# A change to a kernel

A Trainium2 kernel in Tile. Each change is traced through the code before it is run; then its result is given, and at the end why.

## The inputs

From the reference program:

~~~python
kernel_name = 'mk_gnn_preln_d2_gnn_r8_11e7a7'
~~~

The reference program's inputs, by name, type and shape:

~~~text
x: float32 [6250, 128]
src: int32 [200000]
dst: int32 [200000]
edge_attr_4: float32 [200000, 4]
edge_attr_8: float32 [200000, 8]
L0_gnn_W1: float32 [128, 64]
L0_gnn_al1: float32 [4, 16]
L0_gnn_ar1: float32 [4, 16]
L0_gnn_b1: float32 [64]
L0_gnn_W2: float32 [64, 128]
L0_gnn_al2: float32 [1, 128]
L0_gnn_ar2: float32 [1, 128]
L0_gnn_b2: float32 [128]
L1_gnn_W_lin0_feat: float32 [32, 32]
L1_gnn_W_lin1_feat: float32 [32, 32]
L1_gnn_W_lin0_self: float32 [32, 32]
L1_gnn_W_lin1_self: float32 [32, 32]
L1_gnn_W_mlp1: float32 [8, 64]
L1_gnn_W_mlp2: float32 [64, 64]
L1_gnn_W_tp: float32 [4, 64, 32]
L1_gnn_Wf0: float32 [64, 32]
L1_gnn_Wf1: float32 [64, 32]
~~~

## The kernel

This version passes the check below. Parts that the changes do not touch are left out, as marked.

~~~python
import math
from collections import deque
from contextlib import ExitStack
import concourse.bass as bass
import concourse.tile as tile
from concourse import mybir
from concourse.bass import ds
from concourse.masks import make_identity
from concourse._compat import with_exitstack
F32 = mybir.dt.float32
BF16 = mybir.dt.bfloat16
F32R = mybir.dt.float32r
I32 = mybir.dt.int32
I16 = mybir.dt.int16
AF = mybir.ActivationFunctionType
OP = mybir.AluOpType
AX = mybir.AxisListType
SP = mybir.EngineType.SP
PSUM = bass.MemoryType.PSUM
DRAM = bass.MemoryType.DRAM
P = 128
SB = 8
GROUPS = ((0, 8), (8, 8), (16, 8), (24, 8), (32, 2))
K = 34
CAP = P * K
W = 2
WCAP = 128
WSEG = 160
# ... lines 29 to 37 stand in the diff
STEEP = 2.0 ** 60
SPREAD = 60.0
SLOPE = 0.2
EPS = 1e-5
# ... lines 42 to 48 stand in the diff
    NB = -(-N // P)
    FULL = N // P
    REST = N - FULL * P
    HD = W1.shape[1]
    H1, DH = al1.shape
    HID, MUL = Wtp.shape[1], Wtp.shape[2]
    NRAD = attr8.shape[1]
    NCHUNK = E // (GP * GK)
    assert NCHUNK * GP * GK == E and E >= CAP and E % (GP * SEG) == 0
    assert D == P and D == 4 * MUL and 2 * HID == P
    ROWT = E // GP
    NPR = SB // 2
    WB = P // W
    NSW = NB * WB
    NC = -(-NSW // P)
    NKEY = NB * W
    NQ = 4
# ... lines 66 to 72 stand in the diff
    const = ctx.enter_context(tc.tile_pool(name="const", bufs=1))
    dram = ctx.enter_context(tc.tile_pool(name="dram", bufs=1, space=DRAM))
    work = ctx.enter_context(tc.tile_pool(name="work", bufs=2))
    ps_acc = ctx.enter_context(tc.tile_pool(name="ps_acc", bufs=1, space=PSUM))
    ps_one = ExitStack()
# ... lines 78 to 83 stand in the diff
        return ps_sm.tile([P, 512], F32, tag="small", name="small")
    def quad():
        return small().rearrange("p (j c) -> p j c", j=4)
    def bank():
        return ps_bank.tile([P, 512], F32, tag="small" if ps_bank is ps_sm else "bank", name="bank")
    def whole():
        return ps_acc.tile([P, 512], F32, tag="acc", name="whole")
    ident = const.tile([P, P], F32, name="ident")
    make_identity(nc, ident)
    slot = slot_s = const.tile([P, P], F32, name="slot")
    nc.gpsimd.iota(slot, pattern=[[1, P]], base=0, channel_multiplier=0,
                   allow_small_or_imprecise_dtypes=True)
    starts = const.tile([P, NB + 1], F32, name="starts")
    nc.gpsimd.iota(starts, pattern=[[P, NB + 1]], base=0, channel_multiplier=0,
                   allow_small_or_imprecise_dtypes=True)
    own = const.tile([P, 1], F32, name="own")
    nc.gpsimd.iota(own, pattern=[[0, 1]], base=0, channel_multiplier=1,
                   allow_small_or_imprecise_dtypes=True)
    own_start = const.tile([P, 1], F32, name="own_start")
    nc.gpsimd.iota(own_start, pattern=[[0, 1]], base=0, channel_multiplier=P,
                   allow_small_or_imprecise_dtypes=True)
    own_w = const.tile([P, NC], F32, name="own_w")
    nc.gpsimd.iota(own_w, pattern=[[W * P, NC]], base=0, channel_multiplier=W,
                   allow_small_or_imprecise_dtypes=True)
    ones = const.tile([P, 1], F32, name="ones")
    nc.vector.memset(ones, 1.0)
    eps = const.tile([P, 1], F32, name="eps")
    nc.vector.memset(eps, EPS)
    def load_x():
        nc.vector.memset(xt[:, FULL, :], 0.0)
        for b in range(0, FULL, 8):
            n = min(8, FULL - b)
            (nc.scalar, nc.sync)[b // 8 % 2].dma_start(
                xt[:, b:b + n, :], x[b * P:(b + n) * P, :].rearrange("(b p) f -> p b f", p=P))
        nc.scalar.dma_start(xt[:REST, FULL, :], x[FULL * P:, :])
    mid = ctx.enter_context(tc.tile_pool(name="mid", bufs=1))
# ... lines 120 to 227 stand in the diff
            skip_runtime_bounds_check_because="first is clamped to this range where it is computed")
    srcw = pool.tile([P, NB, K], I32, name="srcw")
    dstw = pool.tile([P, NB, K], F32, name="dstw")
    raw_dst = {}
    def load_window(b):
        r = window_start(b)
        nc.sync.dma_start(srcw[:, b, :], src[ds(r, CAP)].rearrange("(p k) -> p k", p=P))
        raw_dst[b] = work.tile([P, K], I32, name="dsti", bufs=AHEAD)
        nc.sync.dma_start(raw_dst[b], dst[ds(r, CAP)].rearrange("(p k) -> p k", p=P))
    def shift_window(b):
# ... lines 238 to 245 stand in the diff
            for j in range(n):
                norm_stats(mv[:, j, :], b0 + j)
        sd = pool.tile([P, n], F32, name=f"sd{n}")
        nc.scalar.activation(sd, mv[:, :, 1], AF.Sqrt, bias=eps)
        scale = pool.tile([P, n], F32, name=f"scale{n}")
        nc.vector.reciprocal(scale, sd)
        bias = pool.tile([P, n], F32, name=f"bias{n}")
        nc.vector.scalar_tensor_tensor(bias, mv[:, :, 0], -1.0, scale, op0=OP.mult, op1=OP.mult)
        return scale, bias
    def transposed(srcs, rows, evict):
        ps = bank().rearrange("p (j c) -> p j c", j=4)
        for j, s in enumerate(srcs):
            nc.tensor.transpose(ps[:rows, j, :], s, ident)
        t = work.tile([P, 4, P], F32, name="transp")
        evict(t[:rows, :len(srcs), :], ps[:rows, :len(srcs), :])
        return t
    def gather(G, table, idx, n):
        for c in range(n):
            nc.gpsimd.indirect_dma_start(
                out=G[:, c, :], out_offset=None, in_=table,
                in_offset=bass.IndirectOffsetOnAxis(ap=idx[:, c:c + 1], axis=0))
# ... lines 267 to 311 left out
        pt = quad()
# ... lines 313 to 347 left out
        si = work.tile([P, GK], I32, name="si")
        di = work.tile([P, GK], I32, name="dgi")
# ... lines 350 to 362 left out
        ps = small()
# ... lines 364 to 370 left out
        nc.vector.tensor_scalar(wide, wide, SPREAD, None, op0=OP.is_gt)
# ... lines 372 to 376 left out
    def once_more(pool, gath, table, R, er, H, again, some, each, then):
# ... lines 378 to 380 left out
        base = pool.tile([P, 1], F32, name="base")
# ... lines 382 to 388 left out
        with tc.If(flag_of(some[0:1, 0:1]) > 0):
            with tc.For_i(0, NB, 1) as b:
                with tc.If(flag_of(again[0:1, ds(b, 1)]) > 0):
# ... lines 392 to 401 left out
                    with tc.For_i(0, NCHUNK, 1) as i:
                        si, di = load_chunk(i)
# ... lines 404 to 418 left out
    def shares(fin, g, acc, n, H):
# ... lines 420 to 423 left out
        nc.vector.tensor_tensor(g.rearrange("p n (h d) -> p n h d", h=H),
                                acc[:, :, :HD].rearrange("p n (h d) -> p n h d", h=H),
                                inv[:, :n, :, None].to_broadcast([P, n, H, d]), op=OP.mult)
    def rows_of(table, b0, n):
        return table[b0 * P:(b0 + n) * P, :].rearrange("(b p) f -> p b f", p=P)
    ext1 = const.tile([D, HD + 2 * H1], F32, name="ext1")
    w1t = transposed([w1_sb], HD, nc.vector.tensor_copy)
    ps = small()
# ... lines 432 to 445 stand in the diff
    table2 = dram.tile([NB * P, R2], F32, name="table2")
    table3 = dram.tile([NB * P, D], F32, name="table3")
    xtd = dram.tile([NB * P, D], F32, name="xtd")
    counts = [dram.tile([NQ, P, NB * QN], BF16, name=f"counts{b}") for b in range(NB)]
    rhs2d = dram.tile([P, NB, 2, C2], BF16, name="rhs2d")
    er2 = mid.tile([P, NB, 1], F32, name="er2")
# ... lines 452 to 454 left out
    slot_k = pool.tile([P, P, 2], BF16, name="slot_k")
    nc.gpsimd.iota(slot_k, pattern=[[1, P], [0, 2]], base=0, channel_multiplier=0,
                   allow_small_or_imprecise_dtypes=True)
    slot_b = pool.tile([P, P], BF16, name="slot_b")
    nc.gpsimd.iota(slot_b, pattern=[[1, P]], base=0, channel_multiplier=0,
                   allow_small_or_imprecise_dtypes=True)
# ... lines 461 to 526 stand in the diff
    ps_dn = ps_one.enter_context(tc.tile_pool(name="ps_dn", bufs=1, space=PSUM))
    slots = ps_one.enter_context(tc.tile_pool(name="ps_slots", bufs=1, space=PSUM)).tile([P, 512], F32, name="slots")
    nc.vector.tensor_copy(slots[:, :P], slot_k.rearrange("p k j -> p (k j)").bitcast(F32))
    nc.vector.tensor_copy(slots[:, P:P + P // 2], slot_b.bitcast(F32))
    slot_k = slots[:, :P].bitcast(BF16).rearrange("p (k j) -> p k j", j=2)
    slot = slots[:, P:P + P // 2].bitcast(BF16)
    b1_sb = const.tile([P, HD], F32, name="b1_sb")
# ... lines 534 to 564 stand in the diff
    HW = 4 * C1 + 1
    rhs1 = [dram.tile([P, NB, HW], BF16, name=f"rhs1{q}") for q in range(H1 // 2)]
    deg1 = pool.tile([P, DENSE1], F32, name="deg1")
    def fill_rhs1(b0, n):
        t = dn.tile([P, HS, R1], F32, tag="some", name="t1c", bufs=1)
        nc.sync.dma_start(t[:, :n], rows_of(table1, b0, n))
        for q in range(H1 // 2):
            x = dn.tile([P, HS, 2, 2, DH + 1], F32, name="x1", bufs=1)
            for j in range(2):
                for h in range(2):
                    g = 2 * q + h
                    xh = x[:, :n, h, j if h == 0 else 1 - j]
                    ex = t[:, :n, HD + (1 + j) * H1 + g:HD + (1 + j) * H1 + g + 1]
                    nc.vector.tensor_tensor(xh[..., :DH], t[:, :n, g * DH:(g + 1) * DH], ex.to_broadcast([P, n, DH]),
                                            op=OP.mult)
                    nc.vector.tensor_copy(xh[..., DH:], ex)
            r = dn.tile([P, HS, HW], BF16, name="rc")
            nc.vector.memset(r[:, :, 2 * C1:2 * C1 + 1], 1.0)
            for h in range(2):
                rh = r[:, :n, h * (2 * C1 + 1):h * (2 * C1 + 1) + 2 * C1].rearrange("p b (f s) -> p b f s", s=3)
                xh = x[:, :n, h].rearrange("p b j d -> p b (j d)")
                nc.scalar.copy(rh[..., 0], xh)
                nc.vector.tensor_tensor(xh, xh, rh[..., 0], op=OP.subtract)
                nc.scalar.copy(rh[..., 1], xh)
# ... lines 589 to 612 stand in the diff
        fetched[c] = run
# ... lines 614 to 620 stand in the diff
        nc.vector.tensor_scalar(key, di, own_w[:, c:c + 1], None, op0=OP.subtract)
        nc.vector.scalar_tensor_tensor(far, key, -1.0, key, op0=OP.add, op1=OP.mult)
        nc.vector.scalar_tensor_tensor(key, hi, float(W), key, op0=OP.mult, op1=OP.add)
        nc.vector.scalar_tensor_tensor(key, far, 1e4, key, op0=OP.mult, op1=OP.add)
        nc.vector.tensor_scalar(hi, si, P - 1, None, op0=OP.bitwise_and)
        lo = far
        nc.vector.tensor_copy(lo, hi)
        m = min(P, NSW - c * P)
        ps = quad()
        for j, v in enumerate((lo, key)):
            nc.tensor.transpose(ps[:, j, :m], v[:m, :], ident[:m, :m])
        t = cut.tile([P, 2, P], BF16, name="turned", bufs=2)
        nc.scalar.copy(t[:, :, :m], ps[:, :2, :m])
        return t
    gath = one.enter_context(tc.tile_pool(name="gath", bufs=6))
    build = one.enter_context(tc.tile_pool(name="build", bufs=2))
    written = set()
    def count(b, quarter):
# ... lines 639 to 642 left out
        for j, (o, m) in enumerate(((lo, P), (ky, NKEY))):
            shape = [P, WQ // 2, m, 2]
# ... lines 645 to 672 left out
        ps = small()
        for j in range(n):
            nc.tensor.matmul(ps[:, 2 * j:2 * j + 2], gt[:HD, j, :], ext2, start=True, stop=True)
        ps = ps[:, :2 * n].rearrange("p (b j) -> p b j", j=2)
        bs = ds(b0, n)
# ... lines 678 to 684 left out
        el = fin.tile([P, 4, 1], F32, name="elc")
# ... lines 686 to 703 left out
        ps = small()
# ... lines 705 to 713 left out
    def dense1():
# ... lines 715 to 726 left out
        for b0, q in passes:
# ... lines 728 to 744 left out
                    up = pool.tile([P, LONG], BF16, tag="row", name="up1", bufs=3)[:, :HS * 4 * P].rearrange(
                        "p (h a) -> p h a", h=HS)
# ... lines 747 to 765 left out
            def end(b0=b0, q=q, sums=sums, total=total):
# ... lines 767 to 772 left out
                for k in range(4):
# ... lines 774 to 777 left out
                    for h in range(2):
                        c = h * (C1 + 1)
                        nc.vector.tensor_reduce(s2[:, k, h], turned[:, 0, c:c + C1].rearrange("p (f s) -> p f s", s=3),
                                                axis=AX.X, op=OP.add)
                    nc.vector.tensor_reduce(v[:, k].rearrange("p h j d -> p h (j d)"),
                                            turned[:, 1:3, :2 * C1].rearrange("p h (f s) -> p h f s", s=3),
                                            axis=AX.X, op=OP.add)
                    if q == 0:
                        nc.vector.tensor_copy(deg1[:, b0 - NG + k:b0 - NG + k + 1], turned[:, 0, C1:C1 + 1])
                for h in range(2):
# ... lines 788 to 790 left out
                    for j in range(2):
                        nc.vector.tensor_tensor(vh[j], vh[j],
                                                pq[:, b0:b0 + 4, j * H1 + g:j * H1 + g + 1].to_broadcast([P, 4, DH + 1]),
                                                op=OP.mult)
                    nc.vector.tensor_add(total[:, :, g * DH:(g + 1) * DH], vh[0][..., :DH], vh[1][..., :DH])
                    nc.vector.tensor_add(total[:, :, HD + g:HD + g + 1], vh[0][..., DH:], vh[1][..., DH:])
                if q == H1 // 2 - 1:
                    finish1(b0, 4, total)
            yield [end]
    split = NG // (P // WB) * (P // WB)
    order = [*range(split, NB), *range(split)]
# ... lines 802 to 808 stand in the diff
    late, kept1 = deque(), {}
    def step(new):
        while late:
            late.popleft()()
        late.extend(new)
    def counting(cb, quarter):
        c = chunks.index(cb * WB // P) + 1
        if quarter == 0 and c < NC and chunks[c] not in tables:
            tables[chunks[c]] = cut_windows(chunks[c])
# ... lines 818 to 820 left out
    def attending(b, s, n, oht):
# ... lines 822 to 827 left out
        def end():
            if b % 4 == 0:
                kept1["sums"] = fin.tile([P, 4, HD + H1], F32, name="sums1", bufs=2)
            acc, sums = kept1["acc"], kept1["sums"]
            nc.scalar.copy(sums[:, b % 4, :], acc[:, :HD + H1])
            nc.vector.tensor_add(sums[:, b % 4, :], sums[:, b % 4, :], acc[:, HD + H1:])
            if b % 4 == 3 or b == NG - 1:
                finish1(b // 4 * 4, b % 4 + 1, sums[:, :b % 4 + 1, :])
        scatter = attend(G, dstw[:, b, s:s + n], n, oht[:, s:s + n, :], pq3[:, b].rearrange("p j s -> p (j s)"), H1,
                         acc_of, s == 0, s + n == K)
# ... lines 838 to 851 stand in the diff
            shift_window(b + AHEAD - 1)
        oht = node_hot(low)
        for q, (s, n) in enumerate(GROUPS):
# ... lines 855 to 874 stand in the diff
                if more:
                    step(next(behind, []))
                    more -= 1
                if todo and len(todo) >= more // 2:
                    step(counting(*todo.popleft()))
# ... lines 880 to 882 left out
    for b in range(NG + AHEAD - 1, NB):
# ... lines 884 to 896 left out
    xt = ctx.enter_context(tc.tile_pool(name="xt", bufs=1)).tile([P, NB, D], F32, name="xt")
    tiles = ctx.enter_context(tc.tile_pool(name="tiles", bufs=1))
# ... lines 899 to 905 left out
        raw = dstc.bitcast(I32)
# ... lines 907 to 922 left out
        ps = small()
# ... lines 924 to 938 left out
    with tc.tile_pool(name="att2", bufs=1) as pool, tc.tile_pool(name="dense", bufs=2) as dense, \
# ... lines 940 to 989 left out
        for b0 in range(0, NB, 2):
# ... lines 991 to 1029 left out
            for k in range(n):
                b = b0 + k
                nc.vector.tensor_reduce(parts[:, k], acc[:, k, :, :3 * R2].rearrange("p j (s f) -> p j f s", s=3),
                                        axis=AX.X, op=OP.add)
# ... lines 1034 to 1044 left out
        def all2():
            load_inputs()
            for b0 in range(0, NB, 4):
                deque(finish2(b0, min(4, NB - b0)), 0)
        def keep2(b, tot):
            nc.vector.tensor_copy(acc2[:, ds(b, 1), :], tot)
        once_more(pool, dense, table2, R2, er2, 1, again, some, keep2, all2)
    cw = ctx.enter_context(tc.tile_pool(name="cw", bufs=2))
    ps_two.close()
    ps_big = ctx.enter_context(tc.tile_pool(name="ps_big3", bufs=2, space=PSUM))
    ps_kept = ctx.enter_context(tc.tile_pool(name="ps_kept", bufs=1, space=PSUM))
# ... lines 1056 to 1062 stand in the diff
    nc.scalar.activation(wo_sb[:, :, MUL:].rearrange("p h (u i) -> p h i u", i=3),
                         wf_sb[:, :, MUL:].rearrange("p h (i u) -> p h i u", i=3), AF.Copy, scale=sin)
    def hidden(n, a8t):
        npr = min(n, NPR)
        rows = NRAD if n <= NPR else 2 * NRAD
        x = a8t[:rows]
        for j, (w, size) in enumerate(((wm1_sb[:rows], NRAD), (wm2_sb, HID))):
            ph = ps_kept.tile([P, 4 * P], F32, tag="layer", name="layer")[:, :npr * P]
            keep(nc.tensor.matmul(ph, w, x[:, :npr * P], start=True, stop=True))
# ... lines 1072 to 1076 left out
    def weigh(n, hid, pw):
        for j in range(min(n, NPR)):
            for c in range(j, n, NPR):
                half = slice(c // NPR * HID, (c // NPR + 1) * HID)
# ... lines 1081 to 1098 left out
        w1 = cw.tile([P, SB, MUL], F32, name="w1", bufs=1)
# ... lines 1100 to 1135 left out
        ps = yield
# ... lines 1137 to 1141 left out
        ps = yield
# ... lines 1143 to 1149 left out
    with tc.tile_pool(name="conv", bufs=1) as pool, tc.tile_pool(name="gath3", bufs=6) as gath:
# ... lines 1151 to 1154 left out
        def close(c):
            a = cw.tile([P, 2, 2 * D], F32, name="acc3")
            keep(nc.scalar.copy(a.rearrange("p s f -> p (s f)"), state["acc"]))
            state["sums"] = [a[:, j] for j in range(2)]
            xb = cw.tile([P, D], F32, name="xb")
            nc.sync.dma_start(xb, xtd[ds(first_node(c), P), :])
            ending = finish3(state["sums"], xb, out[ds(first_node(c), P), :])
            next(ending)
            todo.extend([ending, ending])
# ... lines 1164 to 1212 left out
        for _ in range(3):
            next(second, None)
        oh = hots(0)
        rows = fetch(0)
# ... lines 1217 to 1245 left out
        base = pool.tile([P, 1], F32, name="base")
# ... lines 1247 to 1286 left out
_NAMES = ['x', 'src', 'dst', 'edge_attr_4', 'edge_attr_8',
# ... lines 1288 to 1290 left out
def kernel(**inputs):
# ... lines 1292 to 1295 left out
    arrays, args = {}, []
    for name in _NAMES:
        a = np.ascontiguousarray(inputs[name])
        arrays[f"in_{name}"] = a
        args.append(nc.dram_tensor(f"in_{name}", a.shape, mybir.dt.from_np(a.dtype), kind="ExternalInput").ap())
    src, dst, attr4, attr8 = [np.asarray(arrays[f"in_{name}"]) for name in _NAMES[1:5]]
    shape = tuple(np.asarray(inputs['x']).shape)
    e = src.shape[0]
    n_tiles = -(-e // P)
    def in_tiles(a, fill):
        a = np.concatenate([a, np.full((n_tiles * P - e,) + a.shape[1:], fill, a.dtype)])
# ... lines 1307 to 1315 stand in the diff
        gnn_kernel(tc, *args)
    r = run_bass_kernel_spmd(nc, [arrays], core_ids=[0])
    return r.results[0]["out_x"]
~~~

## The check

Each version is built for the chip and then run in the instruction-level simulator with its race detector on. The run must end, and the outputs must be finite and agree with the reference within bounds. A version can fail by a data race, a semaphore race, a deadlock, NaN or inf, wrong values, a read of memory that it has not written, or a refusal by the build. The simulator fills memory that was never written with NaN and refuses most reads of bytes that still belong to an earlier tile. Tile gives a tile its slot at its first write; tiles of one tag take their slots in the order in which the code first writes them, while other ready work may be reordered; a deadlock over slots is found when the kernel is built.

## Change 1, to the kernel above

~~~diff
--- before.py
+++ after.py
@@ -29,9 +29,8 @@
 WSTEP = 16
 HS = 7
 CT, LT = 24, 40
-LAG = 3
 AHEAD = 4
-DENSE1, LAG_D = 16, 7
+DENSE1, LAG_D, AFTER, AFTER_D = 16, 4, 3, 20
 GP, GK, GSB = 125, 16, 4
 SEG = 40
 FAR = 1.0e30
@@ -42,7 +41,8 @@
 @with_exitstack
 def gnn_kernel(ctx: ExitStack, tc: tile.TileContext, x, src, dst, attr4, attr8,
                W1, al1, ar1, b1, W2, al2, ar2, b2,
-               Wl0, Wl1, Ws0, Ws1, Wm1, Wm2, Wtp, Wf0, Wf1, src_t, dst_t, attr4_t, attr8_t, out):
+               Wl0, Wl1, Ws0, Ws1, Wm1, Wm2, Wtp, Wf0, Wf1, src_t, dst_t, attr4_t, attr8_t, runs,
+               a1_w, a2_w, lin_w, wm1_w, wm2_w, wtp_w, wf_w, out):
     nc = tc.nc
     N, D = x.shape
     E = src.shape[0]
@@ -66,7 +66,8 @@
     QN = P // NQ
     WQ, WBANK = WB // NQ, 4
     assert W == 2 and WCAP == P and WQ % WBANK == 0 and WBANK * NKEY <= 512
-    NROW = (E - WCAP) // WSTEP + 1
+    NROW = runs.shape[0]
+    assert NROW == (E - WCAP) // WSTEP + 1
     NT = src_t.shape[1]
     NCH = -(-NT // CT)
     assert NB % HS == 0 and ROWT % WSEG == 0 and REST and HD == P // 2 and (E - WCAP) % WSTEP == 0
@@ -78,6 +79,7 @@
     ps_sm = ps_one.enter_context(tc.tile_pool(name="ps_sm", bufs=2, space=PSUM))
     ps_pre = ExitStack()
     ps_bank = ps_pre.enter_context(tc.tile_pool(name="ps_bank", bufs=2, space=PSUM))
+    keep = tc.keep_in_program_order
     def big():
         return ps_big.tile([P, 8, P], F32, tag="big", name="big")
     def small():
@@ -120,108 +122,124 @@
     gen = ctx.enter_context(tc.tile_pool(name="gen", bufs=1))
     one = ExitStack()
     pool = one.enter_context(tc.tile_pool(name="att1", bufs=1))
-    fin = one.enter_context(tc.tile_pool(name="fin1", bufs=1))
-    aw = one.enter_context(tc.tile_pool(name="aw", bufs=2))
     seek = ExitStack()
     pre = seek.enter_context(tc.tile_pool(name="pre1", bufs=1))
     xt = pre.tile([P, NB, D], F32, name="xt0")
-    df = seek.enter_context(tc.tile_pool(name="df", bufs=1)).tile([GP, ROWT + 1], F32, name="df")
-    listed = ExitStack()
-    find = listed.enter_context(tc.tile_pool(name="find", bufs=1))
-    both = []
-    for name, v in (("di", dst), ("si", src)):
-        t = find.tile([GP, ROWT + WCAP], I32, name=name)
-        nc.vector.memset(t[:, ROWT:], NB * P)
-        rows = v.rearrange("(p t) -> p t", p=GP)
-        nc.sync.dma_start(t[:, :ROWT], rows)
-        nc.sync.dma_start(t[:GP - 1, ROWT:], rows[1:, :WCAP])
-        both.insert(0, t)
+    find = seek.enter_context(tc.tile_pool(name="find", bufs=1))
+    di = find.tile([GP, ROWT + 1], I32, name="di")
+    nc.vector.memset(di[:, ROWT:], NB * P)
+    rows = dst.rearrange("(p t) -> p t", p=GP)
+    nc.sync.dma_start(di[:, :ROWT], rows)
+    nc.sync.dma_start(di[:GP - 1, ROWT:], rows[1:, :1])
+    def load_weights(*pairs):
+        tiles = []
+        for name, w in pairs:
+            tiles.append(const.tile(list(w.shape), F32, name=name))
+            nc.sync.dma_start(tiles[-1], w)
+        return tiles
     w1_sb = const.tile([D, HD], F32, name="w1_sb")
     nc.scalar.dma_start(w1_sb, W1)
+    a1_sb = const.tile([HD, 2 * H1], F32, name="a1_sb")
+    nc.scalar.dma_start(a1_sb, a1_w)
     load_x()
-    w2_sb = const.tile([HD, D], F32, name="w2_sb")
-    nc.scalar.dma_start(w2_sb, W2)
-    a1_sb = const.tile([HD, 2 * H1], F32, name="a1_sb")
-    nc.vector.memset(a1_sb, 0.0)
-    for j, a in ((0, al1), (1, ar1)):
-        for h in range(H1):
-            nc.scalar.dma_start(a1_sb[h * DH:(h + 1) * DH, j * H1 + h:j * H1 + h + 1],
-                                a[h:h + 1, :].rearrange("o d -> d o"))
-    a2_sb = const.tile([D, 2], F32, name="a2_sb")
-    for j, a in ((0, al2), (1, ar2)):
-        nc.scalar.dma_start(a2_sb[:, j:j + 1], a.rearrange("o d -> d o"))
     first_i = const.tile([1, NB], I32, name="first_i")
     over = const.tile([1, NB], F32, name="over")
     falls_at_all = const.tile([1, NB], F32, name="falls_at_all")
     n_edges = const.tile([1, NB], F32, name="n_edges")
     wfirst = const.tile([P, NC], I32, name="wfirst")
-    runs = dram.tile([NROW, 2, WCAP], I16, name="runs")
-    di = both[1]
-    nc.vector.tensor_copy(df, di[:, :ROWT + 1])
-    falls = find.tile([GP, ROWT], F32, tag="row", name="falls")
-    nc.vector.tensor_tensor(falls, df[:, :ROWT], df[:, 1:], op=OP.is_gt)
-    fall = find.tile([GP, 1], F32, name="fall")
-    nc.vector.tensor_reduce(fall, falls, axis=AX.X, op=OP.max)
+    wstarts = find.tile([GP, NC * P], I16, name="wstarts")
+    nc.gpsimd.iota(wstarts, pattern=[[W, NC * P]], base=0, channel_multiplier=0,
+                   allow_small_or_imprecise_dtypes=True)
+    ones_b = find.tile([GP, 1], BF16, name="ones_b")
+    nc.vector.memset(ones_b, 1.0)
+    df = find.tile([GP, ROWT + 1], F32, name="df")
+    dlow = dram.tile([E], BF16, name="dlow")
+    wseg = pool.tile([P, NC], F32, name="wseg")
+    wseg_i = pool.tile([P, NC], I32, name="wseg_i")
+    NSEG = ROWT // WSEG
+    ps_seek = ps_pre.enter_context(tc.tile_pool(name="ps_seek", bufs=1, space=PSUM))
+    pcount = ps_seek.tile([P, 512], F32, name="pcount")
+    def segments(i0, i1):
+        for i in range(i0, i1):
+            below = find.tile([GP, NC * P], BF16, name="belowc", bufs=2)
+            keep(nc.vector.tensor_scalar(below, wstarts, df[:, i * WSEG:i * WSEG + 1], None, op0=OP.is_gt))
+            for c in range(NC):
+                keep(nc.tensor.matmul(pcount[:, c:c + 1], below[:, c * P:(c + 1) * P], ones_b, start=i + c == 0,
+                                      stop=i == NSEG - 1 and c == NC - 1))
+    def window_segments():
+        keep(nc.vector.tensor_scalar(wseg, pcount[:, :NC], -1.0, 0.0, op0=OP.add, op1=OP.max))
+        keep(nc.vector.tensor_copy(wseg_i, wseg))
+    NQS = NC // 5
+    assert NC % NQS == 0
+    wparts = {}
+    wfound = pool.tile([P, NC], F32, name="wfound")
+    def fetch_parts(q):
+        part = find.tile([P, NQS, WSEG], I32, name="wpart_i", bufs=2)
+        for j in range(NQS):
+            nc.gpsimd.indirect_dma_start(
+                out=part[:, j, :], out_offset=None, in_=dst.rearrange("(s t) -> s t", t=WSEG),
+                in_offset=bass.IndirectOffsetOnAxis(ap=wseg_i[:, q * NQS + j:q * NQS + j + 1], axis=0))
+        wparts[q] = part
+    def count_parts(q):
+        less = find.tile([P, NQS, WSEG], F32, name="wpart")
+        cs = slice(q * NQS, (q + 1) * NQS)
+        keep(nc.vector.tensor_tensor(less, wparts.pop(q), own_w[:, cs, None].to_broadcast([P, NQS, WSEG]), op=OP.is_lt))
+        keep(nc.vector.tensor_reduce(wfound[:, cs], less, axis=AX.X, op=OP.add))
+    def window_rows():
+        keep(nc.vector.scalar_tensor_tensor(wfound, wseg, float(WSEG), wfound, op0=OP.mult, op1=OP.add))
+        keep(nc.vector.tensor_scalar(wfound, wfound, float(E - WCAP), None, op0=OP.min))
+        keep(nc.vector.tensor_copy(wfirst, wfound))
+        keep(nc.vector.tensor_scalar(wfirst, wfirst, WSTEP.bit_length() - 1, None, op0=OP.logical_shift_right))
     NS = ROWT // SEG
-    below = find.tile([GP, NB + 1, NS], F32, name="below")
-    nc.vector.tensor_tensor(below, df[:, 0:ROWT:SEG][:, None, :].to_broadcast([GP, NB + 1, NS]),
-                            starts[:GP, :, None].to_broadcast([GP, NB + 1, NS]), op=OP.is_lt)
     nbelow = find.tile([GP, NB + 1], F32, name="nbelow")
-    nc.vector.tensor_reduce(nbelow, below, axis=AX.X, op=OP.add)
-    ps = small()
-    nc.tensor.matmul(ps[:NB + 1, 0:1], nbelow, ones[:GP], start=True, stop=True)
-    nc.tensor.matmul(ps[:NB + 1, 1:2], fall.to_broadcast([GP, NB + 1]), ones[:GP], start=True, stop=True)
     seg = find.tile([NB + 1, 1], F32, name="seg")
-    nc.vector.tensor_scalar(seg, ps[:NB + 1, 0:1], -1.0, 0.0, op0=OP.add, op1=OP.max)
-    seg_i = find.tile([NB + 1, 1], I32, name="seg_i")
-    nc.vector.tensor_copy(seg_i, seg)
+    found = find.tile([NB + 1, 2], F32, name="found")
     part_i = find.tile([NB + 1, SEG], I32, name="part_i")
-    nc.gpsimd.indirect_dma_start(
-        out=part_i, out_offset=None, in_=dst.rearrange("(s t) -> s t", t=SEG),
-        in_offset=bass.IndirectOffsetOnAxis(ap=seg_i[:, 0:1], axis=0))
-    part = find.tile([NB + 1, SEG], F32, name="part")
-    nc.vector.tensor_copy(part, part_i)
-    nc.vector.tensor_scalar(part, part, own_start[:NB + 1], None, op0=OP.is_lt)
-    found = find.tile([NB + 1, 2], F32, name="found")
-    nc.vector.tensor_reduce(found[:, 1:2], part, axis=AX.X, op=OP.add)
-    nc.vector.scalar_tensor_tensor(found[:, 0:1], seg, float(SEG), found[:, 1:2], op0=OP.mult, op1=OP.add)
-    nc.vector.tensor_copy(found[:, 1:2], ps[:NB + 1, 1:2])
-    pr = small()
-    for j in range(2):
-        nc.tensor.matmul(pr[:1, j * P:j * P + NB + 1], found[:, j:j + 1], ident[:NB + 1, :NB + 1],
-                         start=True, stop=True)
-    ends = find.tile([1, 2, NB + 1], F32, name="ends")
-    nc.vector.tensor_copy(ends, pr[:1, :2 * P].rearrange("o (j b) -> o j b", j=2)[:, :, :NB + 1])
-    first = find.tile([1, NB], F32, name="first")
-    nc.vector.tensor_scalar(first, ends[:, 0, :NB], float(E - CAP), None, op0=OP.min)
-    nc.vector.tensor_copy(first_i, first)
-    nc.vector.tensor_sub(over, ends[:, 0, 1:], first)
-    nc.vector.tensor_scalar(over, over, float(CAP), None, op0=OP.is_gt)
-    nc.vector.tensor_scalar(falls_at_all, ends[:, 1, :NB], 0.5, None, op0=OP.is_gt)
-    nc.vector.tensor_tensor(over, over, falls_at_all, op=OP.max)
-    nc.vector.tensor_sub(n_edges, ends[:, 0, 1:], ends[:, 0, :NB])
-    raws = []
-    LONG = max(ROWT + WCAP, HS * 4 * P)
-    for t in both:
-        raw = pool.tile([P, LONG], BF16, tag="row", name="raw", bufs=3)[:GP, :ROWT + WCAP].bitcast(I16)
-        nc.scalar.copy(raw, t)
-        raws.append(raw)
-    low_i = find.tile([GP, ROWT], I32, tag="row", name="low_i")
-    nc.vector.tensor_scalar(low_i, di[:, :ROWT], P - 1, None, op0=OP.bitwise_and)
-    low = find.tile([GP, ROWT], BF16, name="low")
-    nc.vector.tensor_copy(low, low_i)
-    dlow = dram.tile([E], BF16, name="dlow")
-    nc.sync.dma_start(dlow.rearrange("(p t) -> p t", p=GP), low)
-    listed.close()
-    def write_runs(i, n):
-        per = ROWT // WSTEP
-        j, i, n = i * 2 // n, i % (n // 2), n // 2
-        ends = [(GP - 1) * i // n, (GP - 1) * (i + 1) // n]
-        for p0, p1, m in [(*ends, per)] + [(GP - 1, GP, NROW - (GP - 1) * per)] * (i == n - 1):
-            a = raws[j][p0:p1, :]
-            nc.scalar.dma_start(
-                runs[p0 * per:p0 * per + (p1 - p0) * m, j, :].rearrange("(p r) t -> p r t", r=m),
-                bass.AP(tensor=a.tensor, offset=a.offset, ap=[a.ap[0], [WSTEP, m], [1, WCAP]]))
+    def block_segments():
+        below = find.tile([GP, NB + 1, NS], F32, name="below")
+        keep(nc.vector.tensor_tensor(below, df[:, 0:ROWT:SEG][:, None, :].to_broadcast([GP, NB + 1, NS]),
+                                     starts[:GP, :, None].to_broadcast([GP, NB + 1, NS]), op=OP.is_lt))
+        keep(nc.vector.tensor_reduce(nbelow, below, axis=AX.X, op=OP.add))
+        ps = small()
+        keep(nc.tensor.matmul(ps[:NB + 1, 0:1], nbelow, ones[:GP], start=True, stop=True))
+        keep(nc.vector.tensor_scalar(seg, ps[:NB + 1, 0:1], -1.0, 0.0, op0=OP.add, op1=OP.max))
+        seg_i = find.tile([NB + 1, 1], I32, name="seg_i")
+        keep(nc.vector.tensor_copy(seg_i, seg))
+        nc.gpsimd.indirect_dma_start(
+            out=part_i, out_offset=None, in_=dst.rearrange("(s t) -> s t", t=SEG),
+            in_offset=bass.IndirectOffsetOnAxis(ap=seg_i[:, 0:1], axis=0))
+    def block_firsts():
+        part = find.tile([NB + 1, SEG], F32, name="part")
+        keep(nc.vector.tensor_copy(part, part_i))
+        keep(nc.vector.tensor_scalar(part, part, own_start[:NB + 1], None, op0=OP.is_lt))
+        keep(nc.vector.tensor_reduce(found[:, 1:2], part, axis=AX.X, op=OP.add))
+        keep(nc.vector.scalar_tensor_tensor(found[:, 0:1], seg, float(SEG), found[:, 1:2], op0=OP.mult, op1=OP.add))
+        pr = small()
+        keep(nc.tensor.matmul(pr[:1, :NB + 1], found[:, 0:1], ident[:NB + 1, :NB + 1], start=True, stop=True))
+        ends = find.tile([1, NB + 1], F32, name="ends")
+        keep(nc.vector.tensor_copy(ends, pr[:1, :NB + 1]))
+        first = find.tile([1, NB], F32, name="first")
+        keep(nc.vector.tensor_scalar(first, ends[:, :NB], float(E - CAP), None, op0=OP.min))
+        keep(nc.vector.tensor_copy(first_i, first))
+        keep(nc.vector.tensor_sub(over, ends[:, 1:], first))
+        keep(nc.vector.tensor_scalar(over, over, float(CAP), None, op0=OP.is_gt))
+        keep(nc.vector.tensor_sub(n_edges, ends[:, 1:], ends[:, :NB]))
+    def find_falls():
+        falls = find.tile([GP, ROWT], F32, name="falls")
+        nc.vector.tensor_tensor(falls, df[:, :ROWT], df[:, 1:], op=OP.is_gt)
+        fall = find.tile([GP, 1], F32, name="fall")
+        nc.vector.tensor_reduce(fall, falls, axis=AX.X, op=OP.max)
+        ps = small()
+        nc.tensor.matmul(ps[:1, :NB], ones[:GP], fall.to_broadcast([GP, NB]), start=True, stop=True)
+        nc.vector.tensor_scalar(falls_at_all, ps[:1, :NB], 0.5, None, op0=OP.is_gt)
+        nc.vector.tensor_tensor(over, over, falls_at_all, op=OP.max)
+    def low_parts():
+        low_i = find.tile([GP, ROWT], I32, name="low_i")
+        keep(nc.vector.tensor_scalar(low_i, di[:, :ROWT], P - 1, None, op0=OP.bitwise_and))
+        low = find.tile([GP, ROWT], BF16, name="low")
+        keep(nc.scalar.copy(low, low_i))
+        nc.sync.dma_start(dlow.rearrange("(p t) -> p t", p=GP), low)
+    LONG = HS * 4 * P
     def window_start(b):
         return nc.values_load(
             first_i[0:1, b:b + 1], engines=[SP], min_val=0, max_val=E - CAP,
@@ -238,8 +256,8 @@
         nc.vector.tensor_scalar(dstw[:, b, :], raw_dst.pop(b), -float(b * P), None, op0=OP.add)
     def norm_stats(mv, b):
         st = work.tile([P, 6], F32, name="bnst")
-        nc.vector.bn_stats(st, xt[:, b, :])
-        nc.vector.bn_aggr(mv, st)
+        keep(nc.vector.bn_stats(st, xt[:, b, :]))
+        keep(nc.vector.bn_aggr(mv, st))
     def norm_coefs(pool, b0, n, mv=None):
         if mv is None:
             mv = pool.tile([P, n, 2], F32, name=f"mv{n}")
@@ -432,14 +450,6 @@
     nc.tensor.matmul(ps[:D, :2 * H1], w1t[:HD, 0, :], a1_sb, start=True, stop=True)
     nc.vector.tensor_copy(ext1[:, :HD], w1_sb)
     nc.vector.tensor_copy(ext1[:, HD:], ps[:D, :2 * H1])
-    pw = small()
-    nc.tensor.transpose(pw[:D, :HD], w2_sb, ident[:HD, :HD])
-    w2t = work.tile([D, HD], F32, name="w2t")
-    nc.vector.tensor_copy(w2t, pw[:D, :HD])
-    ps = small()
-    nc.tensor.matmul(ps[:HD, :2], w2t, a2_sb, start=True, stop=True)
-    ext2 = const.tile([HD, 2], F32, name="ext2")
-    nc.vector.tensor_copy(ext2, ps[:HD, :2])
     R1, R2 = HD + 3 * H1, HD + 1
     C2 = 3 * R2 + 1
     table1 = dram.tile([NB * P, R1], F32, name="table1")
@@ -461,66 +471,132 @@
     pq3 = pool.tile([P, NB, 2 * H1, 3], BF16, name="pq3")
     er1 = pool.tile([P, NB, H1], F32, name="er1")
     t1 = pre.tile([P, NB, R1], F32, name="t1")
-    H0 = NB // 8 * 4
-    mv = pre.tile([P, NB - H0, 2], F32, name="mv")
     el = pre.tile([P, NB, H1], F32, name="el")
-    written = deque((H0 // 2 // 4 * 4, H0, (H0 + NB) // 8 * 4, NB))
-    b_out = 0
-    scale, bias = norm_coefs(pre, 0, H0)
-    co = [(scale[:, j:j + 1], bias[:, j:j + 1]) for j in range(H0)]
-    for b0 in range(0, NB, 4):
+    def coefs(b0, n, mv):
+        sd = pre.tile([P, n], F32, name=f"sd{b0}")
+        keep(nc.scalar.activation(sd, mv[:, :, 1], AF.Sqrt, bias=eps))
+        yield
+        scale = pre.tile([P, n], F32, name=f"scale{b0}")
+        keep(nc.vector.reciprocal(scale, sd))
+        bias = pre.tile([P, n], F32, name=f"bias{b0}")
+        keep(nc.vector.scalar_tensor_tensor(bias, mv[:, :, 0], -1.0, scale, op0=OP.mult, op1=OP.mult))
+        for j in range(n):
+            co[b0 + j] = scale[:, j:j + 1], bias[:, j:j + 1]
+    def stats(i):
+        b0, n = 8 * i, 8 if i < NB // 8 - 1 else NB - 8 * i
+        mv = pre.tile([P, n, 2], F32, name=f"mv{i}")
+        for j in range(n):
+            norm_stats(mv[:, j, :], b0 + j)
+        c = coefs(b0, n, mv)
+        next(c)
+        return c
+    co = {}
+    w = HD + 2 * H1
+    def features(b0):
         bs = range(b0, min(b0 + 4, NB))
         hs = []
         for b in bs:
-            h = work.tile([P, D], F32, name="h", bufs=4)
-            nc.scalar.activation(h, xt[:, b, :], AF.Relu, bias=co[b][1], scale=co[b][0])
+            h = pre.tile([P, D], F32, name="hp", bufs=8)
+            keep(nc.scalar.activation(h, xt[:, b, :], AF.Relu, bias=co[b][1], scale=co[b][0]))
             hs.append(h)
-        if b0 < H0:
-            for j in range((NB - H0) * b0 // H0, (NB - H0) * (b0 + 4) // H0):
-                norm_stats(mv[:, j, :], H0 + j)
-        if b0 + 4 == H0:
-            scale, bias = norm_coefs(pre, H0, NB - H0, mv)
-            co += [(scale[:, j:j + 1], bias[:, j:j + 1]) for j in range(NB - H0)]
-        ht = transposed(hs, D, nc.vector.tensor_copy)
+        yield
+        pt = bank().rearrange("p (j c) -> p j c", j=4)
+        for j, h in enumerate(hs):
+            keep(nc.tensor.transpose(pt[:, j, :], h, ident))
+        yield
+        ht = work.tile([P, 4, P], F32, name="transp")
+        keep(nc.scalar.copy(ht[:, :len(hs), :], pt[:, :len(hs), :]))
+        yield
         ps = small()
-        w = HD + 2 * H1
         for j in range(len(bs)):
-            nc.tensor.matmul(ps[:, j * w:(j + 1) * w], ht[:, j, :], ext1, start=True, stop=True)
+            keep(nc.tensor.matmul(ps[:, j * w:(j + 1) * w], ht[:, j, :], ext1, start=True, stop=True))
+        yield
         ps = ps[:, :len(bs) * w].rearrange("p (b f) -> p b f", f=w)
-        nc.scalar.copy(t1[:, b0:b0 + len(bs), :HD + H1], ps[:, :, :HD + H1])
-        nc.vector.tensor_copy(er1[:, b0:b0 + len(bs), :], ps[:, :, HD + H1:])
-        while written and H0 <= b0 + 4 and written[0] <= b0 + len(bs):
-            c = slice(b_out, written.popleft())
-            nc.vector.tensor_scalar(el[:, c], t1[:, c, HD:HD + H1], SPREAD, -SPREAD, op0=OP.min, op1=OP.max)
-            nc.scalar.activation(t1[:, c, HD + H1:HD + 2 * H1], el[:, c], AF.Exp)
-            nc.scalar.activation(t1[:, c, HD + 2 * H1:], el[:, c], AF.Exp, scale=SLOPE)
-            nc.sync.dma_start(rows_of(table1, c.start, c.stop - c.start), t1[:, c])
-            b_out = c.stop
+        keep(nc.scalar.copy(t1[:, b0:b0 + len(bs), :HD + H1], ps[:, :, :HD + H1]))
+        keep(nc.vector.tensor_copy(er1[:, b0:b0 + len(bs), :], ps[:, :, HD + H1:]))
+        yield
+    def write_table(b0, b1):
+        c = slice(b0, b1)
+        keep(nc.vector.tensor_scalar(el[:, c], t1[:, c, HD:HD + H1], SPREAD, -SPREAD, op0=OP.min, op1=OP.max))
+        keep(nc.scalar.activation(t1[:, c, HD + H1:HD + 2 * H1], el[:, c], AF.Exp))
+        keep(nc.scalar.activation(t1[:, c, HD + 2 * H1:], el[:, c], AF.Exp, scale=SLOPE))
+        nc.sync.dma_start(rows_of(table1, b0, b1 - b0), t1[:, c])
+    gens = [features(b0) for b0 in range(0, NB, 4)]
+    def through(k):
+        for d in range(5):
+            if 0 <= k - d < len(gens):
+                next(gens[k - d])
+    c0 = stats(0)
+    keep(nc.vector.tensor_copy(df, di))
+    deque(c0, 0)
+    c1 = stats(1)
+    through(0)
+    segments(0, 1)
+    through(1)
+    deque(c1, 0)
+    segments(1, 5)
+    c2 = stats(2)
+    through(2)
+    through(3)
+    segments(5, 6)
+    deque(c2, 0)
+    segments(6, NSEG)
+    window_segments()
+    for q in range(2):
+        fetch_parts(q)
+    c3 = stats(3)
+    through(4)
+    through(5)
+    block_segments()
+    deque(c3, 0)
+    c4 = stats(4)
+    through(6)
+    through(7)
+    block_firsts()
+    deque(c4, 0)
+    c5 = stats(5)
+    through(8)
+    count_parts(0)
+    fetch_parts(2)
+    deque(c5, 0)
+    low_parts()
+    write_table(0, 24)
+    through(9)
+    through(10)
+    count_parts(1)
+    fetch_parts(3)
+    through(11)
+    through(12)
+    count_parts(2)
+    fetch_parts(4)
+    through(13)
+    write_table(24, 40)
+    through(14)
+    through(15)
+    through(16)
+    write_table(40, NB)
     pq = pool.tile([P, NB, 2 * H1], F32, name="pq")
     node_factors(pq, er1, H1)
     split3(pre, pq3, pq, [P, NB, 2 * H1])
+    for q in range(3, 5):
+        count_parts(q)
+    window_rows()
     sel1 = pool.tile([P, NB, H1], F32, name="sel1")
     nc.vector.tensor_scalar(sel1, t1[:, :, HD:HD + H1], STEEP, None, op0=OP.mult)
     wide1 = widely(pool, t1[:, :, HD:HD + H1])
-    find = seek.enter_context(tc.tile_pool(name="wfind", bufs=1))
-    wstarts = find.tile([GP, NC * P], I16, name="wstarts")
-    nc.gpsimd.iota(wstarts, pattern=[[W, NC * P]], base=0, channel_multiplier=0,
-                   allow_small_or_imprecise_dtypes=True)
-    ones_b = find.tile([GP, 1], BF16, name="ones_b")
-    nc.vector.memset(ones_b, 1.0)
-    NS = ROWT // WSEG
+    find_falls()
+    w2_sb, a2_sb = load_weights(("w2_sb", W2), ("a2_sb", a2_w))
+    pw = small()
+    nc.tensor.transpose(pw[:D, :HD], w2_sb, ident[:HD, :HD])
+    w2t = work.tile([D, HD], F32, name="w2t")
+    nc.vector.tensor_copy(w2t, pw[:D, :HD])
     ps = small()
-    for i in range(NS):
-        below = find.tile([GP, NC * P], BF16, name="belowc", bufs=2)
-        nc.vector.tensor_scalar(below, wstarts, df[:, i * WSEG:i * WSEG + 1], None, op0=OP.is_gt)
-        for c in range(NC):
-            nc.tensor.matmul(ps[:, c:c + 1], below[:, c * P:(c + 1) * P], ones_b, start=i + c == 0,
-                             stop=i == NS - 1 and c == NC - 1)
-    wseg = pool.tile([P, NC], F32, name="wseg")
-    nc.vector.tensor_scalar(wseg, ps[:, :NC], -1.0, 0.0, op0=OP.add, op1=OP.max)
-    wseg_i = pool.tile([P, NC], I32, name="wseg_i")
-    nc.vector.tensor_copy(wseg_i, wseg)
+    nc.tensor.matmul(ps[:HD, :2], w2t, a2_sb, start=True, stop=True)
+    ext2 = const.tile([HD, 2], F32, name="ext2")
+    nc.vector.tensor_copy(ext2, ps[:HD, :2])
     seek.close()
+    fin = one.enter_context(tc.tile_pool(name="fin1", bufs=1))
+    aw = one.enter_context(tc.tile_pool(name="aw", bufs=2))
     ps_pre.close()
     ps_bank = ps_sm
     ps_pe = ps_one.enter_context(tc.tile_pool(name="ps_pe", bufs=1, space=PSUM))
@@ -534,31 +610,10 @@
     nc.scalar.dma_start(b1_sb, bass.AP(tensor=b1.tensor, offset=b1.offset, ap=[[0, P], [1, HD]]))
     b2_sb = const.tile([P, D], F32, name="b2_sb")
     nc.scalar.dma_start(b2_sb, bass.AP(tensor=b2.tensor, offset=b2.offset, ap=[[0, P], [1, D]]))
-    lin = const.tile([D, 2 * D], F32, name="lin")
-    nc.vector.memset(lin, 0.0)
-    for j, (w0, w1) in enumerate(((Wl0, Wl1), (Ws0, Ws1))):
-        for q in range(4):
-            nc.scalar.dma_start(lin[q * MUL:(q + 1) * MUL, j * D + q * MUL:j * D + (q + 1) * MUL],
-                                w1 if q else w0)
-    wm1_sb = const.tile([2 * NRAD, 2 * HID], F32, name="wm1_sb")
-    nc.vector.memset(wm1_sb, 0.0)
-    for j in range(2):
-        nc.scalar.dma_start(wm1_sb[j * NRAD:(j + 1) * NRAD, j * HID:(j + 1) * HID], Wm1)
-    wm2_sb = const.tile([2 * HID, 2 * HID], F32, name="wm2_sb")
-    nc.vector.memset(wm2_sb, 0.0)
-    wtp_sb = const.tile([2 * HID, 4, MUL], F32, name="wtp_sb")
-    for j in range(2):
-        half = slice(j * HID, (j + 1) * HID)
-        nc.scalar.dma_start(wm2_sb[half, half], Wm2)
-        nc.scalar.dma_start(wtp_sb[half], Wtp.rearrange("p x u -> x p u"))
+    lin, wm1_sb, wm2_sb, wtp_sb, wf_sb = load_weights(
+        ("lin", lin_w), ("wm1_sb", wm1_w), ("wm2_sb", wm2_w), ("wtp_sb", wtp_w), ("wf_sb", wf_w))
     nc.vector.tensor_scalar(wtp_sb[:, 0:3, :], wtp_sb[:, 0:3, :], 1.0 / math.sqrt(HID), None, op0=OP.mult)
     nc.vector.tensor_scalar(wtp_sb[:, 3, :], wtp_sb[:, 3, :], 1.0 / math.sqrt(3.0 * HID), None, op0=OP.mult)
-    wf_sb = const.tile([4 * MUL, 2, 4 * MUL], F32, name="wf_sb")
-    nc.vector.memset(wf_sb, 0.0)
-    for h in range(2):
-        for i in range(4):
-            nc.scalar.dma_start(wf_sb[i * MUL:(i + 1) * MUL, h, i * MUL:(i + 1) * MUL],
-                                (Wf1 if i else Wf0)[h * MUL:(h + 1) * MUL, :])
     NG = NB - DENSE1
     dn = one.enter_context(tc.tile_pool(name="dn", bufs=2))
     C1 = 3 * (DH + 1)
@@ -589,24 +644,9 @@
                 nc.vector.tensor_tensor(rh[..., 2], xh, rh[..., 1], op=OP.subtract)
             nc.sync.dma_start(rhs1[q][:, b0:b0 + n], r[:, :n])
     cut = one.enter_context(tc.tile_pool(name="cut", bufs=1))
-    def seek_windows():
-        wfound = pool.tile([P, NC], F32, name="wfound")
-        for c in range(NC):
-            part = cut.tile([P, WSEG], I32, name="wpart_i", bufs=2)
-            nc.gpsimd.indirect_dma_start(
-                out=part, out_offset=None, in_=dst.rearrange("(s t) -> s t", t=WSEG),
-                in_offset=bass.IndirectOffsetOnAxis(ap=wseg_i[:, c:c + 1], axis=0))
-            yield
-            less = cut.tile([P, WSEG], F32, name="wpart")
-            nc.vector.tensor_scalar(less, part, own_w[:, c:c + 1], None, op0=OP.is_lt)
-            nc.vector.tensor_reduce(wfound[:, c:c + 1], less, axis=AX.X, op=OP.add)
-        nc.vector.scalar_tensor_tensor(wfound, wseg, float(WSEG), wfound, op0=OP.mult, op1=OP.add)
-        nc.vector.tensor_scalar(wfound, wfound, float(E - WCAP), None, op0=OP.min)
-        nc.vector.tensor_copy(wfirst, wfound)
-        nc.vector.tensor_scalar(wfirst, wfirst, WSTEP.bit_length() - 1, None, op0=OP.logical_shift_right)
     fetched = {}
     def fetch_run(c):
-        run = cut.tile([P, 2, WCAP], I16, name="run", bufs=2)
+        run = cut.tile([P, 2, WCAP], I32, name="run", bufs=2)
         nc.gpsimd.indirect_dma_start(
             out=run.rearrange("p j t -> p (j t)"), out_offset=None, in_=runs.rearrange("n j t -> n (j t)"),
             in_offset=bass.IndirectOffsetOnAxis(ap=wfirst[:, c:c + 1], axis=0))
@@ -614,7 +654,7 @@
     def cut_windows(c):
         run = fetched.pop(c)
         si, di = run[:, 0, :], run[:, 1, :]
-        hi = cut.tile([P, WCAP], I16, name="hi")
+        hi = cut.tile([P, WCAP], I32, name="hi")
         nc.vector.tensor_scalar(hi, si, 7, None, op0=OP.logical_shift_right)
         key = cut.tile([P, WCAP], F32, name="key")
         far = cut.tile([P, WCAP], F32, name="far")
@@ -802,7 +842,6 @@
     steps = [(b, quarter) for b in order for quarter in range(NQ)]
     chunks = list(dict.fromkeys(b * WB // P for b in order))
     tables = {}
-    seeking = seek_windows()
     behind = dense1()
     n_dense = DENSE1 // 4 * (H1 // 2) * (2 + 2 * (NB // HS))
     done = taken = 0
@@ -838,14 +877,13 @@
         return [scatter, end] if s + n == K else [scatter]
     for b in range(AHEAD):
         load_window(b)
+    for c in chunks[:2]:
+        fetch_run(c)
     for b in range(AHEAD):
         shift_window(b)
     low = load_low(0)
+    tables[chunks[0]] = cut_windows(chunks[0])
     for b in range(NG):
-        if b == LAG - 1:
-            deque(seeking, 0)
-        if b == LAG:
-            tables[chunks[0]] = cut_windows(chunks[0])
         if b + AHEAD < NB:
             load_window(b + AHEAD)
         if b:
@@ -855,20 +893,12 @@
             step(attending(b, s, n, oht))
             if q == 2 and b + 1 < NG:
                 low = load_low(b + 1)
-            if b < LAG - 1:
-                for _ in range(2):
-                    next(seeking, None)
-            if b + 1 < LAG:
-                write_runs(b * len(GROUPS) + q, (LAG - 1) * len(GROUPS))
-            if b == 1 or b == 2 and q < NB // HS - len(GROUPS):
-                fill_rhs1(((b - 1) * len(GROUPS) + q) * HS, HS)
-            if b == LAG - 1 and q == 3:
-                for c in chunks[:2]:
-                    fetch_run(c)
-            due = len(steps) * ((b - LAG) * K + s + n) // ((NG - LAG) * K)
+            if b == 0 or b == 1 and q < NB // HS - len(GROUPS):
+                fill_rhs1((b * len(GROUPS) + q) * HS, HS)
+            due = min(len(steps), len(steps) * (b * K + s + n) // ((NG - AFTER) * K))
             todo = deque(steps[done:max(done, due)])
             done = max(done, due)
-            due = n_dense * ((b - LAG_D) * K + s + n) // ((NG - LAG_D) * K)
+            due = min(n_dense, n_dense * ((b - LAG_D) * K + s + n) // ((NG - LAG_D) * K - AFTER_D))
             more = max(0, due - taken)
             taken = max(taken, due)
             while todo or more:
@@ -1056,7 +1086,6 @@
     kept = ps_kept.tile([P, 4 * P], F32, name="kept")
     slot = kept[:, :P]
     nc.vector.tensor_copy(slot, slot_s)
-    keep = tc.keep_in_program_order
     wo_sb = cw.tile([4 * MUL, 2, D], F32, name="wo_sb", bufs=1)
     sin = math.sin(math.pi / 8.0) / math.sqrt(2.0 * MUL) / math.sqrt(20.0)
     nc.scalar.activation(wo_sb[:, :, :MUL], wf_sb[:, :, :MUL], AF.Copy, scale=sin)
@@ -1307,9 +1336,33 @@
         return np.ascontiguousarray(np.swapaxes(a.reshape((n_tiles, P) + a.shape[1:]), 0, 1))
     by_row = np.zeros((attr8.shape[1], -(-n_tiles // SB) * SB * P), attr8.dtype)
     by_row[:, :e] = attr8.T
+    g = lambda name: np.asarray(arrays[f"in_{name}"])
+    views = [np.lib.stride_tricks.sliding_window_view(a, WCAP)[::WSTEP] for a in (src, dst)]
+    runs = np.ascontiguousarray(np.stack(views, axis=1))
+    heads, size = g("L0_gnn_al1").shape
+    a1_w = np.zeros((heads * size, 2 * heads), np.float32)
+    for j, a in enumerate((g("L0_gnn_al1"), g("L0_gnn_ar1"))):
+        for h in range(heads):
+            a1_w[h * size:(h + 1) * size, j * heads + h] = a[h]
+    a2_w = np.ascontiguousarray(np.stack([g("L0_gnn_al2")[0], g("L0_gnn_ar2")[0]], axis=1))
+    def diagonal(ws):
+        n, m = ws[0].shape
+        w = np.zeros((len(ws) * n, len(ws) * m), np.float32)
+        for i, a in enumerate(ws):
+            w[i * n:(i + 1) * n, i * m:(i + 1) * m] = a
+        return w
+    lin_w = np.concatenate([diagonal([g(f"L1_gnn_W_lin0_{k}")] + [g(f"L1_gnn_W_lin1_{k}")] * 3)
+                            for k in ("feat", "self")], axis=1)
+    wm1_w, wm2_w = [diagonal([g(f"L1_gnn_W_mlp{k}")] * 2) for k in (1, 2)]
+    wtp_w = np.concatenate([np.swapaxes(g("L1_gnn_W_tp"), 0, 1)] * 2, axis=0)
+    mul = g("L1_gnn_Wf0").shape[1]
+    wf_w = np.stack([diagonal([g("L1_gnn_Wf0")[h * mul:(h + 1) * mul]] + [g("L1_gnn_Wf1")[h * mul:(h + 1) * mul]] * 3)
+                     for h in range(2)], axis=1)
     for name, a in (("src_tiles", in_tiles(src, 0)), ("dst_tiles", in_tiles(dst, -(-shape[0] // P) * P)),
-                    ("attr_4_tiles", in_tiles(attr4, 0)), ("attr_8_rows", by_row)):
-        arrays[name] = a
+                    ("attr_4_tiles", in_tiles(attr4, 0)), ("attr_8_rows", by_row), ("runs", runs), ("a1_w", a1_w),
+                    ("a2_w", a2_w), ("lin_w", lin_w), ("wm1_w", wm1_w), ("wm2_w", wm2_w), ("wtp_w", wtp_w),
+                    ("wf_w", wf_w)):
+        a = arrays[name] = np.ascontiguousarray(a)
         args.append(nc.dram_tensor(name, a.shape, mybir.dt.from_np(a.dtype), kind="ExternalInput").ap())
     args.append(nc.dram_tensor("out_x", shape, F32, kind="ExternalOutput").ap())
     with tile.TileContext(nc) as tc:
~~~

### Trace

1. The diff, in order.
- Constants: `LAG` goes; `LAG_D` 7→4; `AFTER`, `AFTER_D` are new.
- Signature: `runs` and seven prepared weights become DRAM inputs.
- `NROW` now comes from `runs.shape[0]`, with an assert. `keep` is defined early.
- Seek section: pool `find` is reworked; `pcount` gets its own PSUM pool `ps_seek`; the window search moves into functions; `runs` is no longer built on chip; `fin` and `aw` open later.
- `norm_stats` is wrapped in `keep`. The `ext2` block moves down.
- Table 1 stage: five-stage generators `features`, driven by `through(k)`, with `write_table` calls between them.
- Weights are loaded whole by `load_weights`.
- `run` and `hi` become I32; `seek_windows` goes.
- Main loop: pacing changes, with `fetch_run` and `cut_windows` before the loop.
- Host: builds the new arrays.

2. Sizes. `stats(5)` must be the last group, so NB // 8 = 6, and NB % 7 == 0 gives NB = 49. Then NC = ceil(49·64/128) = 25, NQS = 5, and 25 % 5 = 0. `gens` has ceil(49/4) = 13 entries, and `through(0..16)` covers 12 + 4. For `segments(6, NSEG)` to be sensible ROWT must be 1120 or more.

3. Are `co` entries set before use? `through(2)` needs blocks 8..11, and `deque(c1, 0)` stands earlier. `through(4)` needs 16..19, after c2. `through(6)` needs 24..27, after c3. `through(8)` needs 32..35, after `deque(c4, 0)`. `through(10)` needs 40..43, after c5. `through(12)` needs block 48, which `stats(5)` covers with n = 9. Every key is present. Each generator has five yields and gets five `next` calls, so no StopIteration is raised.

4. Does the five-stage pipeline overrun its slots? In `through(k)` the order is: activations of gen k, transposes of k-1, copy of k-2, matmuls of k-3, eviction of k-4. `bank()` has two slots: gen k-1 is written while k-2 is live, and k-3 was copied out one call earlier. `hp` has eight slots and two groups live. `small()` holds k-3 and k-4; `block_segments` and `block_firsts` come between calls, when only one feature tile is pending, and evict their own tile at once. The two slots suffice.

5. Which stage writes t1? The last one: `keep(nc.scalar.copy(t1[:, b0:b0 + len(bs), :HD + H1], ps[:, :, :HD + H1]))`. It stands after four yields, so it runs on the fifth `next`, that is d = 4. In `through(k)` gens[k-4] writes t1.
First trips: `through(4)` writes blocks 0..3 and `through(5)` writes 4..7.
Middle: `through(8)` writes gens[4], blocks 16..19; `through(9)` writes gens[5], blocks 20..23.
Last: `through(16)` writes gens[12], block 48.

6. Does each `write_table` come after its blocks?
- `write_table(40, NB)` stands after `through(16)`: all 13 gens are done.
- `write_table(24, 40)` stands after `through(13)`: gens[9], blocks 36..39, is done in that call.
- `write_table(0, 24)` stands between `low_parts()` and `through(9)`. The last call before it is `through(8)`, so t1 is written only for blocks 0..19. It needs gens[5], whose matmuls ran in `through(8)` at d = 3 but whose copy into t1 comes in `through(9)`.

So `nc.vector.tensor_scalar(el[:, c], t1[:, c, HD:HD + H1], ...)` with c = 0:24 reads t1 blocks 20..23 before any instruction writes them.

7. Can something else fill those bytes first? `t1 = pre.tile(...)` has no memset in the printed lines. Its writers are the feature copy and the two Exp activations in `write_table`, which write columns HD + H1 onward only after the read. Tile orders by the accesses as traced, so the read becomes an earlier reader and the copy in `through(9)` follows it as a write after a read. On ScalarE `keep` also holds that copy behind the two Exp activations of `write_table(0, 24)`, which read the `el` that this `tensor_scalar` writes. No schedule puts the write first. The table DMA `nc.sync.dma_start(rows_of(table1, b0, b1 - b0), t1[:, c])` would also send columns 0..HD+H1 of those blocks unwritten, and nothing rewrites those table rows afterwards.

8. Remaining places.
- `pcount`: `start=i + c == 0` clears one bank once, and no other matmul uses that bank. The ordered matmuls go to other columns; the Trainium skill's PSUM page says clear bits overwrite and set bits add, so the later segments accumulate correctly.
- `wpart_i` has two slots: fetches 0 and 1, then count 0 before fetch 2, count 1 before fetch 3, count 2 before fetch 4. This closes.
- `find_falls` multiplies `ones[:GP]` by a broadcast `fall` into one partition and updates `over` after `block_firsts` wrote it.
- `runs`: stacking (src, dst) matches `si, di = run[:, 0, :], run[:, 1, :]`, and I32 `run` matches int32 inputs. `wfirst` is ready from `window_rows` before `fetch_run`.
- Weights: `wf_w` stacks to [4·MUL, 2, 4·MUL], `wtp_w` to [2·HID, 4, MUL], and `lin_w` to [D, 2D], as the old DMAs built them. The `_NAMES` order is left out.
- `node_factors` and `widely` run before `fin` and `aw` exist; their bodies are partly left out, so nothing rests on them.

9. Weighing. The read of t1 blocks 20..23 by `write_table(0, 24)` is certain on every schedule and comes early in the run. Those bytes are unwritten, so NaN or a refused read follows; the first event is the read itself, with a NaN downstream as the lesser alternative. The forecast is a failure by a read of unwritten memory.

Verdict before the run: it reads memory that it has not written, or goes out of bounds (chance of passing: 4 in 100).

### Result

The version read memory that it had not written, or went out of bounds.

~~~text
RuntimeError: Attempt to read data for sbuf tensor t1_220 (id: 45) accessed memory that's partially uninitialized
~~~

## Trying a fix

Step 6 found it: the refused tile `t1_220` is `t1`, and `write_table(0, 24)` reads blocks 20..23, still unwritten. A repair can put that call behind `through(9)`; exchanging the two lines keeps the three table ranges and the pipeline, and the other two calls already stand late enough.

~~~diff
--- before.py
+++ after.py
@@ -561,6 +561,6 @@
     deque(c5, 0)
     low_parts()
+    through(9)
     write_table(0, 24)
-    through(9)
     through(10)
     count_parts(1)
~~~

`through(9)` ends gens[5], so all of blocks 0..23 hold their features when the clamp and the table DMA read them. No tile, slot or PSUM bank is added, and `through(9)` needs nothing from `write_table`. The remaining risk is a second fault in the reworked search, the new pacing or the prepared weights, which the early stop hid. Chance of passing: 85 in 100.

The patched version passed the check.

The run confirms that the patch cures the fault: the read of blocks 20..23 now stands behind the copy that fills them, and the simulator accepted the rest of the change with it; the patched version was not run on a chip. It gives up only the place of the first table write, one `through` call later. The printed lines show no other `write_table` call that needs the same mend.

## Why change 1 failed

The rule is that a read must stand in the code after the writes of all that it reads; here, after the call that runs the last stage of `features` for its last block. Tile orders the accesses as they are traced, so a copy that stands later in the code can only follow the read. Before the change, `written[0] <= b0 + len(bs)`, tested after the copy of the same trip, protected these lines.

A chip would be harmed (not run): the table DMA would send leftover SBUF bytes as features of those blocks, no printed line rewrites the rows, and `fill_rhs1` reads table1 back.

The trace in hindsight. The forecast was right, and by the real cause. Steps 5 and 6 decided it, and they hold. Recounted, NB = 49, 13 generators, NC = 25 and 16 as the last useful k agree with the code. The failing run bears out step 7: no other writer filled those bytes first. The pass of the patched version settles, for the simulator, the questions of steps 4 and 8 on bank slots, `pcount` and `wpart_i`. Step 8 left the order of `_NAMES`, and parts of `node_factors` and `widely`, to left-out lines and rested nothing on them.

To carry over. When a loop is recast as staged generators, count which call runs the stage that writes the buffer, and compare the last block it has finished with the slice that each hand-placed consumer reads.
